# A change to a kernel

A Trainium2 kernel in raw Bass. Each change is traced through the code before it is run; then its result is given, and at the end why.

## The inputs

From the reference program:

~~~python
kernel_name = 'mk_xattn_ffn_d1_seqx_r4_6bf2ae'
~~~

The reference program's inputs, by name, type and shape:

~~~text
x: float32 [32, 256, 256]
fside_BxSxS_0: float32 [32, 256, 256]
ctx_1024: float32 [32, 256, 256]
mask_Bx16xSxS_bk1: bool [32, 16, 256, 256]
L0_xattn_Wq: float32 [1024, 256]
L0_xattn_bq: float32 [1024]
L0_xattn_Wk: float32 [1024, 256]
L0_xattn_bk: float32 [1024]
L0_xattn_Wgk: float32 [1024, 256]
L0_xattn_bgk: float32 [1024]
L0_xattn_Wv: float32 [1024, 256]
L0_xattn_bv: float32 [1024]
L0_xattn_Wgv: float32 [1024, 256]
L0_xattn_bgv: float32 [1024]
L0_xattn_Wo: float32 [256, 1024]
L0_xattn_bo: float32 [256]
L0_ffn_kernel: bfloat16 [256, 256]
L0_ffn_input_scale: float32 [1]
L0_ffn_kernel_scale: float32 [1]
L0_ffn_bias: bfloat16 [256]
~~~

## The kernel

This version passes the check below. Parts that the changes do not touch are left out, as marked.

~~~python
from contextlib import ExitStack
import concourse.bass as bass
from concourse import mybir
F32 = mybir.dt.float32
F32R = mybir.dt.float32r
BF16 = mybir.dt.bfloat16
FP8E5 = mybir.dt.float8e5
U8 = mybir.dt.uint8
U32 = mybir.dt.uint32
ALU = mybir.AluOpType
ACT = mybir.ActivationFunctionType
AX_X = mybir.AxisListType.X
P = 128
B, S, D, H = 32, 256, 256, 16
DK = 64
NK = 2 * S
QT = S // P
DT = D // P
KT = NK // P
GH = 4
NG = H // GH
GW = GH * DK
SCORE_SCALE = -1.0 / DK ** 0.5
LN_EPS = 1e-5
MASK_WEIGHT = 2.0 ** 116
E4_MAGIC = 1.5 * 2.0 ** 20
E4_MIN_NORMAL = 2.0 ** -6
E4_OVERFLOW = 1.69e33
PLACES = {
    (1, "A"): ("wo_prev", 0), (6, "B"): ("xq_prev", 0), (7, "B"): ("ff_prev", 0), (11, "A"): ("zt_next", 0),
    (0, "A"): ("k0", 1), (0, "B"): ("q", 1), (2, "A"): ("k1", 1), (2, "B"): ("v0", 1), (3, "A"): ("v1", 1),
    (4, "A"): ("k0", 2), (4, "B"): ("q", 2), (5, "A"): ("k1", 2), (6, "A"): ("v0", 2), (7, "A"): ("v1", 2),
    (8, "A"): ("k0", 3), (8, "B"): ("q", 3), (9, "A"): ("k1", 3), (9, "B"): ("v0", 3), (10, "A"): ("v1", 3),
    (12, "A"): ("k0", 0), (12, "B"): ("q", 0), (13, "A"): ("k1", 0), (14, "A"): ("v0", 0), (15, "A"): ("v1", 0),
}
SLOT_ORDER = [(h, place) for h in range(H) for place in "AB"]
PROLOGUE = [("zt_next", 0), ("q", 0), ("k0", 0), ("k1", 0), ("v0", 0), ("v1", 0)]
PREV = ("wo_prev", "xq_prev", "ff_prev")
FIRST_PLACE = (0, "A")
def chunks_of(first, last):
    def kept(place, chunk):
        kind, group = chunk
        if first and kind in PREV:
            return False
        return not (last and (kind == "zt_next" or place[0] >= 12))
    return {place: PLACES[place] for place in SLOT_ORDER if place in PLACES and kept(place, PLACES[place])}
FIRST = list(chunks_of(True, False).values())
STEADY = list(chunks_of(False, False).values())
KV = ("k0", "k1", "v0", "v1")
K_KINDS = ("k0", "k1")
V_KINDS = ("v0", "v1")
ZQ = ("zt_next", "q")
assert (H - 1, "B") not in PLACES
def count_before(b, kinds):
    per = sum(kind in kinds for kind, _ in STEADY)
    head = sum(kind in kinds for kind, _ in PROLOGUE)
    if isinstance(b, int) and b == 0:
        return head
    return per * b + (head + sum(kind in kinds for kind, _ in FIRST) - per)
ALL_KINDS = KV + ZQ + PREV
TAIL_AT = count_before(B - 1, ALL_KINDS) + len(chunks_of(False, True))
TOTAL_CHUNKS = TAIL_AT + len(PREV)
KV_TURN = {chunk: i % 2 for i, chunk in enumerate(chunk for chunk in STEADY if chunk[0] in KV)}
class Chunks:
    def __init__(self, b, first=False, last=False):
        self.b, self.at = b, chunks_of(first, last)
        self.order = list(self.at)
    def before(self, place, kinds=ALL_KINDS):
        n = sum(self.at[p][0] in kinds for p in self.order[:self.order.index(place)])
        return count_before(self.b, kinds) + n
    def through(self, kind, group, kinds=ALL_KINDS):
        for p in self.order:
            if self.at[p] == (kind, group):
                return self.before(p, kinds) + 1
        raise KeyError(kind)
def xattn_ffn_kernel(nc, x, side_t, ctx_t, mask, wq_t, bq, wk_t, bk, wgk_t, bgk, wv_t, bv, wgv_t, bgv,
                     wo_t, bo, ffn_w, s_in, s_k, ffn_bias, out):
    with ExitStack() as ctx:
        def sb(name, shape, dt):
            return ctx.enter_context(nc.sbuf_tensor(name, shape, dt))
        def psum(name, shape, dt=F32):
            return ctx.enter_context(nc.psum_tensor(name, shape, dt))
        def sem(name):
            return ctx.enter_context(nc.semaphore(name))
# ... lines 85 to 87 left out
        wo_sb = sb("wo_sb", [P, H * DK // P, D], F32)
# ... lines 89 to 101 left out
        xbo = sb("xbo", [P, QT, D], F32)
        zt_hi = sb("zt_hi", [P, DT, S], F32R)
        zt_lo = sb("zt_lo", [P, DT, S], F32R)
        o_t = sb("o_t", [P, H // 2, S], F32)
# ... lines 106 to 117 left out
        q_hh = sb("q_hh", [P, 2, GH, S], F32R)
        q_lo = sb("q_lo", [P, 2, GH, S], F32R)
        k_hl = sb("k_hl", [P, 2, GH, NK], F32R)
        v_hl = sb("v_hl", [P, 2, KT, GH, 2 * DK], F32R)
        mask_sb = sb("mask_sb", [P, 2, GH * QT * S], U8)
        k_split = sb("k_split", [P, 2, NK], F32R)
        kv_out = sb("kv_out", [P, 2, 512], F32)
        zq_out = sb("zq_out", [P, 512], F32)
        probs = sb("probs", [P, 2, QT, NK], F32)
        pt_hi = sb("pt_hi", [P, 2, KT, S], F32R)
        pt_lo = sb("pt_lo", [P, 2, KT, S], F32R)
        neg_max = sb("neg_max", [P, 2, QT], F32)
        sums = sb("sums", [P, 2, QT], F32)
        recips = sb("recips", [P, 2, QT], F32)
        o_lo = sb("o_lo", [DK, S], F32)
        ps_scores = psum("ps_scores", [P, 2, QT, NK])
        ps_pt = psum("ps_pt", [P, 2, 2, S])
        ps_o = psum("ps_o", [P, 512])
        ps_misc = psum("ps_misc", [P, 512])
        w_loaded = [sem("w_loaded0"), sem("w_loaded1")]
        w_split = sem("w_split")
        w_hi_done = sem("w_hi_done")
        consts_loaded = sem("consts_loaded")
        wo_loaded = sem("wo_loaded")
        ident_zero = sem("ident_zero")
        ident_done = sem("ident_done")
        consts_done = sem("consts_done")
        ffn_chain = sem("ffn_chain")
        prep_chain = sem("prep_chain")
        zeros_done = sem("zeros_done")
        mask_loaded = [sem("mask_loaded0"), sem("mask_loaded1")]
# ... lines 149 to 156 left out
        misc_free = sem("misc_free")
# ... lines 158 to 165 left out
        olo_done = sem("olo_done")
        o_done = sem("o_done")
# ... lines 168 to 178 left out
        bn_y = sem("bn_y")
        mv_y = sem("mv_y")
        var_y = sem("var_y")
        rstd_y = sem("rstd_y")
# ... lines 183 to 188 left out
        QUANT_STEPS = 5
        K_PLACES = 16 * 4
# ... lines 191 to 193 left out
        block = ctx.enter_context(nc.Block())
        waits_passed = {e: sem(f"waits_passed_{e}") for e in ("sp", "pool", "dve")}
        def wait_apart(engine, name, semaphore, value):
            engine.wait_ge(semaphore, value)
            engine.sem_inc(waits_passed[name], 1)
        @block.sync
        def _(sp):
            def load_mask(b, n):
                if not (isinstance(b, int) and b == 0 and n < 2):
                    wait_apart(sp, "sp", scores_done, H * b + GH * (n - 1))
                src = one(mask, b).rearrange("o p n -> (o p) n")
                sp.dma_start(mask_sb[:, n % 2, :],
                             src[:, n * GH * QT * S:(n + 1) * GH * QT * S]).then_inc(mask_loaded[n % 2], 16)
            def one(ap, b):
                return ap[b:b + 1] if isinstance(b, int) else ap[bass.ds(b, 1)]
            def load_x(b):
                sp.dma_start(x_sb[:], one(x, b).rearrange("o (t p) d -> p (o t) d", p=P)).then_inc(x_loaded, 16)
            def load_side(b):
                sp.dma_start(side_raw[:],
                             one(side_t, b).rearrange("o (t p) k -> p (o t) k", p=P)).then_inc(side_loaded, 16)
            def load_ctx(b):
                sp.dma_start(scr_b[:].rearrange("p (t k) -> p t k", t=DT),
                             one(ctx_t, b).rearrange("o (t p) k -> p (o t) k", p=P)).then_inc(ctx_loaded, 16)
            def load_weight(i):
                n = names[i]
                if i >= 2:
                    sp.wait_ge(w_split, i - 1)
                sp.dma_start(stage[i % 2].rearrange("p (t n) -> p t n", t=DT),
                             w_src[n].rearrange("(t p) n -> p t n", p=P)).then_inc(w_loaded[i % 2], 16)
            def place_keys(kind, n, kv_through):
                wait_apart(sp, "sp", kv_ready, kv_through)
                for e in range(2):
                    k = k_hl[:, n % 2, 2 * int(kind[1]) + e, :]
                    own, other = slice(e * DK, (e + 1) * DK), slice((1 - e) * DK, (2 - e) * DK)
                    sp.dma_start(k[own].bitcast(F32), k_split[own, 0, :].bitcast(F32)).then_inc(k_placed, 16)
                    sp.dma_start(k[other].bitcast(F32), k_split[own, 1, :].bitcast(F32)).then_inc(k_placed, 16)
# ... lines 230 to 235 left out
            load_mask(0, 1)
            sp.dma_start(wo_sb[:], wo_t.rearrange("(t p) n -> p t n", p=P)).then_inc(wo_loaded, 16)
            for i in range(2, len(names)):
                load_weight(i)
            place_keys("k0", 0, 1)
            place_keys("k1", 0, 2)
            def store(b):
                wait_apart(sp, "sp", out_done, b + 1)
                sp.dma_start(one(out, b).rearrange("o (t p) d -> p (o t) d", p=P), y[:]).then_inc(out_stored, 16)
            def batch(b, first=False, last=False):
                c = Chunks(b, first, last)
                for h in range(H):
                    if h == 0:
                        if not first:
                            load_mask(b, 1)
                        if not last:
                            wait_apart(sp, "sp", kv_split, 2 * (b + 1))
                            load_side(b + 1)
                    if h == 2:
                        load_mask(b, 2)
                    if h == 3 and not last:
                        wait_apart(sp, "sp", xbo_done, b + 1)
                        load_x(b + 1)
                    if h == 6:
                        if not last:
                            if not first:
                                wait_apart(sp, "sp", xq_done, b)
                            load_ctx(b + 1)
                        load_mask(b, 3)
                    if h == 9 and not first:
                        store(b - 1)
                    if h == 10 and not last:
                        load_mask(b + 1, 0)
                    kind, n = c.at.get((h, "A"), ("", 0))
                    if kind in K_KINDS:
                        place_keys(kind, n, c.before((h, "A"), KV) + 1)
            batch(0, first=True)
            with sp.Fori(1, B - 1) as b:
                batch(b)
            batch(B - 1, last=True)
            store(B - 1)
            sp.wait_ge(out_stored, 16 * B)
        @block.gpsimd
        def _(pool):
            for dst, src in (
                (qk_bias[:, 0, :], bq),
                (qk_bias[:, 1, :], bk),
                (qk_bias[:, 2, :], bgk),
                (bo_rows[:], bo.rearrange("(o n) -> o n", o=1).broadcast_to([P, D])),
                (fb_rows[:], ffn_bias.rearrange("(o n) -> o n", o=1).broadcast_to([P, D])),
                (s_in_col, s_in.rearrange("(o n) -> o n", o=1).broadcast_to([P, 1])),
                (s_k_col, s_k.rearrange("(o n) -> o n", o=1).broadcast_to([P, 1])),
                (xq[:].rearrange("p (t n) -> p t n", t=DT), ffn_w.rearrange("(t p) n -> p t n", p=P)),
                (v_bias[:, 0, :], bv.rearrange("(o n) -> o n", o=1).broadcast_to([P, H * DK])),
                (v_bias[:, 1, :], bgv.rearrange("(o n) -> o n", o=1).broadcast_to([P, H * DK])),
            ):
                nc.gpsimd.dma_start(dst, src).then_inc(consts_loaded, 16)
            nc.gpsimd.memset(minus_half[:], -0.5)
            nc.gpsimd.memset(ident[:], 0.0).then_inc(ident_zero, 1)
            pool.wait_ge(ident_zero, 1)
            nc.gpsimd.affine_select(out=ident[:], in_=ident[:], compare_op=ALU.not_equal, fill=1.0, base=0,
                                    pattern=[[-1, P]], channel_multiplier=1).then_inc(ident_done, 1)
            def rstd_of(which, mv_ready, var_ready, rstd_ready, n):
                wait_apart(pool, "pool", mv_ready, QT * n)
                nc.gpsimd.tensor_scalar(var_eps[:, which, :], mv[:, which, :, 1], 1.0, LN_EPS,
                                        ALU.mult, ALU.add).then_inc(var_ready, 1)
                pool.wait_ge(var_ready, n)
                nc.gpsimd.tensor_tensor(rstd[:, which, :], var_eps[:, which, :], minus_half[:],
                                        ALU.pow).then_inc(rstd_ready, 1)
            def split_rows(n, part):
                loaded = (side_loaded, ctx_loaded)[part]
                raw = (side_raw[:], scr_b[:].rearrange("p (t k) -> p t k", t=DT))[part]
                keys = slice(part * S, (part + 1) * S)
                wait_apart(pool, "pool", loaded, 16 * n)
                nc.gpsimd.tensor_scalar(kv_hi[:, :, keys], raw, 1.0, 0.0, ALU.mult, ALU.add).then_inc(kvhi_done, 1)
                pool.wait_ge(kvhi_done, 2 * (n - 1) + part + 1)
                nc.gpsimd.tensor_tensor(kv_lo[:, :, keys], raw, kv_hi[:, :, keys].bitcast(F32),
                                        ALU.subtract).then_inc(kv_split, 1)
            def copy_x(b):
                pool.wait_ge(z_done, QT * (b + 1))
                for t in range(QT):
                    i = nc.gpsimd.tensor_tensor(xbo[:, t, :], x_sb[:, t, :], bo_rows[:], ALU.add)
                i.then_inc(xbo_done, 1)
            def split_chunk(kind, n, copied, before, k_before):
                src = kv_out[:, KV_TURN[kind, n], :]
                r = n % 2
                if kind in K_KINDS:
                    hi, lo = k_split[:, 0, :], k_split[:, 1, :]
                else:
                    half = int(kind[1])
                    v = v_hl[:, r, 2 * half:2 * half + 2, :, :].rearrange("p k h d -> p (k h) d")
                    src = src.rearrange("p (k d) -> p k d", d=DK)
                    hi, lo = v[:, :, 0:DK], v[:, :, DK:2 * DK]
                wait_apart(pool, "pool", misc_free, copied)
                if kind in K_KINDS and not (isinstance(k_before, int) and k_before == 0):
                    wait_apart(pool, "pool", k_placed, K_PLACES * k_before)
                nc.gpsimd.tensor_scalar(hi, src, 1.0, 0.0, ALU.mult, ALU.add).then_inc(kv_hi_part, 1)
                pool.wait_ge(kv_hi_part, before + 1)
                nc.gpsimd.tensor_tensor(lo, src, hi.bitcast(F32), ALU.subtract).then_inc(kv_ready, 1)
            def norm(g):
                wait_apart(pool, "pool", recip_done, g + 1)
                for t in range(QT):
                    nc.gpsimd.tensor_scalar(probs[:, slot_of(g), t, :], probs[:, slot_of(g), t, :],
                                            recips[:, slot_of(g), t:t + 1], 1.0,
                                            ALU.mult, ALU.mult).then_inc(norm_done, 1)
            def scale_quant_in(b):
                wait_apart(pool, "pool", z2_done, QT * (b + 1))
                nc.gpsimd.tensor_scalar(scr_a[:], z2[:], rs_in_col, 1.0, ALU.mult, ALU.mult).then_inc(v_done, 1)
            def finish(b, ff_freed):
                pool.wait_ge(misc_free, ff_freed)
                for t in range(QT):
                    nc.gpsimd.tensor_tensor(f1[:, t, :], f1[:, t, :], fb_rows[:], ALU.add).then_inc(f2_done, 1)
                pool.wait_ge(f2_done, QT * (b + 1))
                nc.gpsimd.tensor_tensor(y[:], y[:], f1[:], ALU.add).then_inc(out_done, 1)
            rstd_of(1, mv_x, var_x, rstd_x, 1)
            split_rows(1, 0)
            split_rows(1, 1)
            pool.wait_ge(consts_done, 1)
            for j, (kind, n) in enumerate(PROLOGUE[2:]):
                split_chunk(kind, n, j + 3, j, j)
            slot = [0]
            def slot_of(g):
                return slot[0]
            def batch(b, first=False, last=False):
                c = Chunks(b, first, last)
                def split_at(place):
                    if c.at.get(place, ("",))[0] in KV:
                        split_chunk(*c.at[place], c.before(place) + 1, c.before(place, KV), c.before(place, K_KINDS))
                for h in range(H):
                    split_at((h - 1, "B"))
                    if not (last and h == H - 1):
                        slot[0] = (h + 1) % 2
                        norm(H * b + h + 1)
                    split_at((h, "A"))
                    if h == 2:
                        if not first:
                            rstd_of(0, mv_y, var_y, rstd_y, b)
                        copy_x(b)
                    if h == 3 and not first:
                        scale_quant_in(b - 1)
                    if h == 7 and not last:
                        rstd_of(1, mv_x, var_x, rstd_x, b + 2)
                    if h == 8 and not first:
                        finish(b - 1, Chunks(b, first, last).through("ff_prev", 0))
                    if h == 10 and not last:
                        pool.wait_ge(misc_full, Chunks(b, first, last).through("v1", 3))
                        split_rows(b + 2, 0)
                    if h == 11 and not last:
                        split_rows(b + 2, 1)
            norm(0)
            batch(0, first=True)
            with pool.Fori(1, B - 1) as b:
                batch(b)
            batch(B - 1, last=True)
            rstd_of(0, mv_y, var_y, rstd_y, B)
            scale_quant_in(B - 1)
            finish(B - 1, TOTAL_CHUNKS)
        @block.tensor
        def _(pe):
            mm = nc.tensor.matmul
            def split_product(dst, a_hi, a_lo, b_hi, b_lo):
                n = 0
                for t in range(DT):
                    for a, c in ((a_hi, b_hi), (a_lo, b_hi), (a_hi, b_lo)):
                        n += 1
                        last = mm(dst, a(t), c(t), start=(n == 1), stop=(n == 3 * DT))
                return last
            def chunk(c, place, first=False):
                kind, n = c.at[place]
                start = c.before(place)
                pe.wait_ge(misc_free, start)
                if kind == "q":
                    pe.wait_ge(zq_ready, c.before(place, ZQ))
                if kind == "k0" and n == 0:
                    pe.wait_ge(kv_split, 2 * (c.b + 2))
                run_chunk(kind, n, c.b).then_inc(misc_full, 1)
            def run_chunk(kind, n, b):
                if kind == "q":
                    for p in range(GH // 2):
                        cols = slice((n * GH // 2 + p) * P, (n * GH // 2 + p + 1) * P)
                        last = split_product(ps_misc[:, p * S:(p + 1) * S],
                                             lambda t: w_hi["q"][:, t, cols], lambda t: w_lo["q"][:, t, cols],
                                             lambda t: zt_hi[:, t, :], lambda t: zt_lo[:, t, :])
                elif kind in ("k0", "k1"):
                    p = n * GH // 2 + int(kind[1])
                    cols = slice(p * P, (p + 1) * P)
                    for w, keys in (("k", slice(0, S)), ("gk", slice(S, NK))):
                        last = split_product(ps_misc[:, keys],
                                             lambda t: w_hi[w][:, t, cols], lambda t: w_lo[w][:, t, cols],
                                             lambda t: kv_hi[:, t, keys], lambda t: kv_lo[:, t, keys])
                elif kind in ("v0", "v1"):
                    half = int(kind[1])
                    w = ("v", "gv")[half]
                    cols = slice(n * GW, (n + 1) * GW)
                    for i in range(2):
                        keys = slice((2 * half + i) * P, (2 * half + i + 1) * P)
                        dst = ps_misc[:, i * GW:(i + 1) * GW]
                        last = split_product(dst, lambda t: kv_hi[:, t, keys], lambda t: kv_lo[:, t, keys],
                                             lambda t: w_hi[w][:, t, cols], lambda t: w_lo[w][:, t, cols])
                elif kind == "zt_next":
                    pe.wait_ge(z_done, QT * (b + 2))
                    last = transpose_z()
                elif kind == "wo_prev":
                    pe.wait_ge(wo_loaded, 16)
                    pe.wait_ge(o_done, H * b)
                    for t in range(QT):
                        for p in range(H // 2):
                            last = mm(ps_misc[:, t * D:(t + 1) * D], o_t[:, p, t * P:(t + 1) * P], wo_sb[:, p, :],
                                      start=(p == 0), stop=(p == H // 2 - 1))
                elif kind == "xq_prev":
                    pe.wait_ge(xq_done, b)
                    dst = ps_misc[:, 0:256].bitcast(BF16)
                    for t in range(DT):
                        for q in range(QT):
                            last = nc.tensor.transpose(dst[:, t * S + q * P:t * S + (q + 1) * P],
                                                       xq[:, q * D + t * P:q * D + (t + 1) * P], ident_bf[:])
                elif kind == "ff_prev":
                    for q in range(QT):
                        for t in range(DT):
                            last = mm(ps_misc[:, q * D:(q + 1) * D], xq_t[:, t, q * P:(q + 1) * P], ffn_q[:, t, :],
                                      start=(t == 0), stop=(t == DT - 1))
                return last
            def transpose_z():
                for t in range(DT):
                    for q in range(QT):
                        last = nc.tensor.transpose(ps_misc[:, t * S + q * P:t * S + (q + 1) * P],
                                                   scr_a[:, q * D + t * P:q * D + (t + 1) * P], ident[:])
                return last
            def scores(h, g, free=True):
                n, i = h // GH, h % GH
                if free:
                    pe.wait_ge(exp_done, QT * (g - 1))
                for t in range(QT):
                    dst = ps_scores[:, h % 2, t, :]
                    rows = slice(t * P, (t + 1) * P)
                    mm(dst, q_hh[:, n % 2, i, rows], k_hl[:, n % 2, i, :], start=True, stop=False)
                    mm(dst, q_lo[:, n % 2, i, rows], k_hl[:, n % 2, i, :], start=False, stop=False)
                    m = mask_sb[:, n % 2, (i * QT + t) * S:(i * QT + t + 1) * S].bitcast(FP8E5)
                    last = mm(dst[:, 0:S], mask_weight[:], m, start=False, stop=True)
                last.then_inc(scores_done, 1)
            def transposes(h, g, first=False):
                pe.wait_ge(norm_done, QT * (g + 1))
                for k in range(2):
                    if not first:
                        pe.wait_ge(ptlo_done, 2 * g - 1 + k)
                    for j in range(2):
                        for t in range(QT):
                            kt = 2 * k + j
                            last = nc.tensor.transpose(ps_pt[:, k, j, t * P:(t + 1) * P],
                                                       probs[:, h % 2, t, kt * P:(kt + 1) * P], ident[:])
                    last.then_inc(pt_full, 1)
            def outputs(h, g, first=False):
                pe.wait_ge(ptlo_done, 2 * (g + 1))
                if not first:
                    pe.wait_ge(o_done, g)
                n, i = h // GH, h % GH
                for kt in range(KT):
                    for pt in (pt_hi, pt_lo):
                        last = mm(ps_o[:, 0:S], v_hl[:, n % 2, kt, i, :], pt[:, h % 2, kt, :],
                                  start=(kt == 0 and pt is pt_hi), stop=(kt == KT - 1 and pt is pt_lo))
                last.then_inc(o_full, 1)
# ... lines 497 to 500 left out
            for j, (kind, n) in enumerate(PROLOGUE[1:]):
                pe.wait_ge(misc_free, j + 1)
                pe.wait_ge(w_split, {"q": 1, "k0": 3, "k1": 3, "v0": 4, "v1": 5}[kind])
                if kind == "q":
                    pe.wait_ge(zq_ready, 1)
# ... lines 506 to 514 left out
            def batch(b, first=False, last=False):
                c = Chunks(b, first, last)
                def do(place):
                    if place in c.at:
                        chunk(c, place)
                for h in range(H):
                    g = H * b + h
                    ahead = h + 2
                    if not (last and ahead >= H):
                        nxt = ahead // GH % NG
                        if ahead % GH == 0:
                            bb = b + ahead // H
                            pe.wait_ge(mask_loaded[nxt % 2], 16 * (2 * bb + nxt // 2 + 1))
                            pe.wait_ge(zq_ready, c.through("q", nxt, ZQ))
                            pe.wait_ge(k_placed, K_PLACES * c.through("k0", nxt, K_KINDS))
                        if ahead % GH == 2:
                            if ahead == 2:
                                if not first:
                                    pe.wait_ge(k_placed, K_PLACES * count_before(b, K_KINDS))
                            else:
                                pe.wait_ge(k_placed, K_PLACES * c.through("k1", nxt, K_KINDS))
                        scores(ahead % H, g + 2)
                    do((h, "A"))
                    transposes(h, g, first and h == 0)
                    if not (first and h == 0):
                        if (h - 1) % GH == 0:
                            n = (h - 1) // GH
                            if n > 0:
                                pe.wait_ge(kv_ready, c.through("v1", n, KV))
                        outputs((h - 1) % H, g - 1, first and h == 1)
                    do((h, "B"))
# ... lines 546 to 550 left out
            for j, kind in enumerate(PREV):
                pe.wait_ge(misc_free, TAIL_AT + j)
                run_chunk(kind, 0, B).then_inc(misc_full, 1)
        @block.scalar
        def _(act):
            def copy_out(kind, n):
# ... lines 557 to 570 left out
                return last
            def chunk(kind, n, before, kv_before, zq_before, b, early=False):
                if kind in V_KINDS:
                    return
                act.wait_ge(misc_full, before + 1)
                if kind in KV:
                    if not (early and kv_before < 2):
                        act.wait_ge(kv_ready, kv_before - 1)
                    copy_out(kind, n).then_inc(misc_free, 1)
                elif kind in ZQ:
                    if not (early and zq_before < 1):
                        act.wait_ge(zq_ready, zq_before)
                    copy_out(kind, n).then_inc(misc_free, 1)
                elif kind == "xq_prev":
                    nc.scalar.copy(xq_t[:].rearrange("p t s -> p (t s)"),
                                   ps_misc[:, 0:256].bitcast(BF16)).then_inc(misc_free, 1)
                elif kind == "ff_prev":
                    nc.scalar.activation(f1[:].rearrange("p t d -> p (t d)"), ps_misc[:], ACT.Copy,
                                         scale=ss_col).then_inc(misc_free, 1)
            def exps(h, g, free=True):
                act.wait_ge(min_done, g + 1)
                if free:
                    act.wait_ge(pt_full, 2 * (g - 1))
                for t in range(QT):
                    nc.scalar.activation(probs[:, h % 2, t, :], ps_scores[:, h % 2, t, :], ACT.Exp,
                                         bias=neg_max[:, h % 2, t:t + 1], scale=-1.0,
                                         accum_out=sums[:, h % 2, t:t + 1]).then_inc(exp_done, 1)
            def pt_his(h, g, free=True):
                for k in range(2):
                    act.wait_ge(pt_full, 2 * g + k + 1)
                    if free and k == 0:
                        act.wait_ge(o_full, g - 1)
                    nc.scalar.copy(pt_hi[:, h % 2, 2 * k:2 * k + 2, :], ps_pt[:, k, :, :]).then_inc(pthi_done, 1)
            def o_los(g, first=False):
                act.wait_ge(o_full, g + 1)
                if not first:
                    act.wait_ge(o_done, g)
                nc.scalar.copy(o_lo[:], ps_o[DK:P, 0:S]).then_inc(olo_done, 1)
            for j, (kind, n) in enumerate(PROLOGUE):
                if j == 1:
                    act.wait_ge(consts_done, 1)
                kv, zq = (sum(k in kinds for k, _ in PROLOGUE[:j]) for kinds in (KV, ZQ))
                chunk(kind, n, j, kv, zq, 0, early=True)
            exps(0, 0, free=False)
            def batch(b, first=False, last=False):
                c = Chunks(b, first, last)
                def do(place):
                    if place in c.at:
                        chunk(*c.at[place], c.before(place), c.before(place, KV), c.before(place, ZQ), b)
                for h in range(H):
                    g = H * b + h
                    if not (first and h < 2):
                        o_los(g - 2, first and h == 2)
                    if not (last and h == H - 1):
                        exps((h + 1) % H, g + 1, free=not (first and h == 0))
                    do((h, "A"))
                    pt_his(h, g, free=not (first and h < 2))
                    do((h, "B"))
            batch(0, first=True)
            with act.Fori(1, B - 1) as b:
                batch(b)
            batch(B - 1, last=True)
            o_los(H * B - 2)
            o_los(H * B - 1)
            for j, kind in enumerate(PREV):
                if kind != "wo_prev":
                    chunk(kind, 0, TAIL_AT + j, 0, 0, B)
        @block.vector
        def _(dve):
            V = nc.vector
            def e4m3fn(v, t, dst, n, halves=(0, 1)):
                base = QUANT_STEPS * n - QUANT_STEPS
                def step(i, ins):
                    ins.then_inc(quant_chain, 1)
                    dve.wait_ge(quant_chain, base + i)
                if 0 in halves:
                    step(1, V.tensor_scalar(t.bitcast(U32), v.bitcast(U32), 0x7F800000, None, ALU.bitwise_and))
                    step(2, V.tensor_scalar(t, t, E4_MIN_NORMAL, E4_MAGIC, ALU.max, ALU.mult))
                    step(3, V.tensor_tensor(v, v, t, ALU.add))
                if 1 not in halves:
                    return None
                step(4, V.tensor_tensor(v, v, t, ALU.subtract))
                step(5, V.scalar_tensor_tensor(out=t, in0=v, scalar=E4_OVERFLOW, in1=v, op0=ALU.mult, op1=ALU.mult))
                return V.scalar_tensor_tensor(out=dst, in0=t, scalar=0.0, in1=v, op0=ALU.mult, op1=ALU.add)
            def split_chunk(kind, n, copied, before):
                twice = []
                if kind == "q":
                    hh = q_hh[:, n % 2].rearrange("p (a e) s -> p e a s", e=2)
                    ql = q_lo[:, n % 2].rearrange("p (a e) s -> p e a s", e=2)
                    src = zq_out[:].rearrange("p (a s) -> p a s", s=S)
                    parts = []
                    for e in range(2):
                        own, other = slice(e * DK, (e + 1) * DK), slice((1 - e) * DK, (2 - e) * DK)
                        parts.append((hh[own, e], ql[own, e], src[own]))
                        twice.append((hh[other, e], src[own]))
                else:
                    parts = [(zt_hi[:].rearrange("p t s -> p (t s)"), zt_lo[:].rearrange("p t s -> p (t s)"), zq_out[:])]
                dve.wait_ge(misc_free, copied)
                for hi, _, src in parts:
                    last = V.tensor_copy(hi, src)
                last.then_inc(zq_hi_part, 1)
                for hi, src in twice:
                    V.tensor_copy(hi, src)
                dve.wait_ge(zq_hi_part, before + 1)
                for hi, lo, src in parts:
                    last = V.tensor_tensor(lo, src, hi.bitcast(F32), ALU.subtract)
                last.then_inc(zq_ready, 1)
            def moments(which, src, bn_ready, mv_ready, n):
                for t in range(QT):
                    V.bn_stats(stats[:, which, t, :], src[:, t, :]).then_inc(bn_ready, 1)
                for t in range(QT):
                    wait_apart(dve, "dve", bn_ready, QT * (n - 1) + t + 1)
                    V.bn_aggr(mv[:, which, t, :], stats[:, which, t, :]).then_inc(mv_ready, 1)
            def normalise(which, dst, src, done):
                for t in range(QT):
                    V.tensor_scalar(dst[:, t * D:(t + 1) * D], src[:, t, :], mv[:, which, t, 0:1],
                                    rstd[:, which, t:t + 1], ALU.subtract, ALU.mult).then_inc(done, 1)
            def copy_values(kind, n, before, kv_before):
                cols = slice(n * GW, (n + 1) * GW)
                dve.wait_ge(misc_full, before + 1)
                dve.wait_ge(kv_ready, kv_before - 1)
                bias = v_bias[:, int(kind[1]):int(kind[1]) + 1, cols].broadcast_to([P, 2, GW])
                V.tensor_tensor(kv_out[:, KV_TURN[kind, n], :].rearrange("p (k c) -> p k c", c=GW),
                                ps_misc[:].rearrange("p (k c) -> p k c", c=GW), bias, ALU.add).then_inc(misc_free, 1)
            def chunk(kind, n, before, zq_before, kv_before, b):
                if kind in ZQ:
                    split_chunk(kind, n, before + 1, zq_before)
                elif kind in V_KINDS:
                    copy_values(kind, n, before, kv_before)
                elif kind == "wo_prev":
                    dve.wait_ge(misc_full, before + 1)
                    dve.wait_ge(xbo_done, b)
                    if not (isinstance(b, int) and b == 1):
                        dve.wait_ge(out_stored, 16 * (b - 1))
                    V.tensor_tensor(y[:].rearrange("p t d -> p (t d)"), ps_misc[:],
                                    xbo[:].rearrange("p t d -> p (t d)"), ALU.add).then_inc(misc_free, 1)
                    dve.wait_ge(misc_free, before + 1)
                    moments(0, y, bn_y, mv_y, b)
            def mins(h, g):
                dve.wait_ge(scores_done, g + 1)
                V.tensor_reduce(neg_max[:, h % 2, :], ps_scores[:, h % 2, :, :], AX_X, ALU.min).then_inc(min_done, 1)
            def recip(h, g):
                dve.wait_ge(exp_done, QT * (g + 1))
                V.reciprocal(recips[:, h % 2, :], sums[:, h % 2, :]).then_inc(recip_done, 1)
            def pt_los(h, g):
                for k in range(2):
                    dve.wait_ge(pthi_done, 2 * g + k + 1)
                    V.tensor_tensor(pt_lo[:, h % 2, 2 * k:2 * k + 2, :], ps_pt[:, k, :, :],
                                    pt_hi[:, h % 2, 2 * k:2 * k + 2, :].bitcast(F32),
                                    ALU.subtract).then_inc(ptlo_done, 1)
            def o_adds(h, g):
                dve.wait_ge(olo_done, g + 1)
                e = h % 2
                V.tensor_tensor(o_t[e * DK:(e + 1) * DK, h // 2, :], ps_o[0:DK, 0:S], o_lo[:],
                                ALU.add).then_inc(o_done, 1)
            dve.wait_ge(x_loaded, 16)
            moments(1, x_sb, bn_x, mv_x, 1)
            V.memzero(q_lo[:].rearrange("p a b c -> p (a b c)").bitcast(F32)).then_inc(zeros_done, 1)
            dve.wait_ge(rstd_x, 1)
            normalise(1, scr_a, x_sb, z_done)
            dve.wait_ge(ident_done, 1)
            V.tensor_copy(ident_bf[:], ident[:])
            V.tensor_scalar(mask_weight[:], ident[:], MASK_WEIGHT, None, ALU.mult).then_inc(prep_chain, 1)
            dve.wait_ge(consts_loaded, 16 * 10)
            chain = [1]
            def link(ins):
                chain[0] += 1
                ins.then_inc(prep_chain, 1)
                dve.wait_ge(prep_chain, chain[0])
            link(V.tensor_scalar(qk_bias[:, 0, :], qk_bias[:, 0, :], SCORE_SCALE, None, ALU.mult))
            link(V.reciprocal(scales[:, 2:4], scales[:, 0:2]))
            link(V.tensor_tensor(ss_col, s_in_col, s_k_col, ALU.mult))
            v_w = xbo[:].rearrange("p a b -> p (a b)")
            t_w = y[:].rearrange("p a b -> p (a b)")
            link(V.tensor_scalar(v_w, xq[:], rs_k_col, None, ALU.mult))
            e4m3fn(v_w, t_w, ffn_q[:].rearrange("p t n -> p (t n)"), 1).then_inc(consts_done, 1)
            def split_weight(i):
                n = names[i]
                scale = SCORE_SCALE if n == "q" else 1.0
                raw = stage[i % 2]
                hi = w_hi[n][:].rearrange("p t n -> p (t n)")
                dve.wait_ge(w_loaded[i % 2], 16 * (i // 2 + 1))
                V.tensor_scalar(hi, raw, scale, None, ALU.mult).then_inc(w_hi_done, 1)
                dve.wait_ge(w_hi_done, i + 1)
                V.scalar_tensor_tensor(out=w_lo[n][:].rearrange("p t n -> p (t n)"), in0=raw, scalar=scale,
                                       in1=hi.bitcast(F32), op0=ALU.mult, op1=ALU.subtract).then_inc(w_split, 1)
# ... lines 757 to 764 left out
            recip(0, 0)
            def quantise(b, half):
                if half == 0:
                    dve.wait_ge(v_done, b)
                last = e4m3fn(scr_a[:], scr_b[:], xq[:], b + 1, (half,))
                if half == 1:
                    last.then_inc(xq_done, 1)
            def normalise_y(b):
                dve.wait_ge(rstd_y, b)
                normalise(0, z2, y, z2_done)
            def batch(b, first=False, last=False):
                c = Chunks(b, first, last)
                def do(place):
                    if place in c.at:
                        chunk(*c.at[place], c.before(place), c.before(place, ZQ), c.before(place, KV), b)
                for h in range(H):
                    g = H * b + h
                    if not (first and h < 2):
                        o_adds((h - 2) % H, g - 2)
                    if not (last and h == H - 1):
                        recip((h + 1) % H, g + 1)
                    if not (last and h >= H - 2):
                        mins((h + 2) % H, g + 2)
                    do((h, "A"))
                    pt_los(h, g)
                    do((h, "B"))
                    if h == 3 and not first:
                        normalise_y(b)
                    if h in (4, 5) and not first:
                        quantise(b, h - 4)
                    if h == 6 and not last:
                        dve.wait_ge(x_loaded, 16 * (b + 2))
                        moments(1, x_sb, bn_x, mv_x, b + 2)
                    if h == 8 and not last:
                        dve.wait_ge(rstd_x, b + 2)
                        normalise(1, scr_a, x_sb, z_done)
            batch(0, first=True)
            with dve.Fori(1, B - 1) as b:
                batch(b)
            batch(B - 1, last=True)
            o_adds(H - 2, H * B - 2)
            o_adds(H - 1, H * B - 1)
            chunk("wo_prev", 0, TAIL_AT, 0, 0, B)
            normalise_y(B)
            quantise(B, 0)
            quantise(B, 1)
def kernel(**inputs):
    import numpy as np
    import concourse.bacc as bacc
    from concourse.bass_utils import run_bass_kernel_spmd
    a = {k: np.asarray(v) for k, v in inputs.items()}
    w = {k[len("L0_xattn_"):]: v for k, v in a.items() if k.startswith("L0_xattn_")}
    m = a["mask_Bx16xSxS_bk1"].reshape(B, H, QT, P, S).transpose(0, 3, 1, 2, 4).reshape(B, P, H * QT * S)
    def columns(name):
        return w[name].reshape(-1, P).T
    arrays = {
        "x": a["x"],
        "side_t": a["fside_BxSxS_0"].transpose(0, 2, 1),
# ... lines 823 to 832 left out
    args = [nc.dram_tensor(k, v.shape, mybir.dt.from_np(v.dtype), kind="ExternalInput").ap()
            for k, v in arrays.items()]
    args.append(nc.dram_tensor("out_dram", (B, S, D), F32, kind="ExternalOutput").ap())
# ... lines 836 to 839 left out
~~~

## The check

Each version is built for the chip and then run in the instruction-level simulator with its race detector on. The run must end, and the outputs must be finite and agree with the reference within bounds. A version can fail by a data race, a semaphore race, a deadlock, NaN or inf, wrong values, a read of memory that it has not written, or a refusal by the build. The simulator fills memory that was never written with NaN and refuses most reads of bytes that still belong to an earlier tile.

## Change 1, to the kernel above

~~~diff
--- before.py
+++ after.py
@@ -27,16 +27,17 @@
 E4_MIN_NORMAL = 2.0 ** -6
 E4_OVERFLOW = 1.69e33
 PLACES = {
-    (1, "A"): ("wo_prev", 0), (6, "B"): ("xq_prev", 0), (7, "B"): ("ff_prev", 0), (11, "A"): ("zt_next", 0),
-    (0, "A"): ("k0", 1), (0, "B"): ("q", 1), (2, "A"): ("k1", 1), (2, "B"): ("v0", 1), (3, "A"): ("v1", 1),
-    (4, "A"): ("k0", 2), (4, "B"): ("q", 2), (5, "A"): ("k1", 2), (6, "A"): ("v0", 2), (7, "A"): ("v1", 2),
-    (8, "A"): ("k0", 3), (8, "B"): ("q", 3), (9, "A"): ("k1", 3), (9, "B"): ("v0", 3), (10, "A"): ("v1", 3),
-    (12, "A"): ("k0", 0), (12, "B"): ("q", 0), (13, "A"): ("k1", 0), (14, "A"): ("v0", 0), (15, "A"): ("v1", 0),
+    (0, "A"): ("k0", 1), (0, "B"): ("q", 1), (1, "A"): ("k1", 1), (1, "B"): ("wo0_prev", 0),
+    (2, "A"): ("wo1_prev", 0), (2, "B"): ("v0", 1), (3, "A"): ("v1", 1),
+    (4, "A"): ("k0", 2), (4, "B"): ("q", 2), (5, "A"): ("k1", 2), (5, "B"): ("v0", 2), (6, "A"): ("v1", 2),
+    (7, "A"): ("xq_prev", 0), (7, "B"): ("k0", 3), (8, "A"): ("q", 3), (8, "B"): ("v0", 3),
+    (9, "A"): ("k1", 3), (9, "B"): ("v1", 3), (10, "A"): ("ff_prev", 0), (11, "A"): ("zt_next", 0),
+    (12, "A"): ("q", 0), (12, "B"): ("k0", 0), (13, "A"): ("k1", 0), (14, "A"): ("v0", 0), (15, "A"): ("v1", 0),
 }
 SLOT_ORDER = [(h, place) for h in range(H) for place in "AB"]
 PROLOGUE = [("zt_next", 0), ("q", 0), ("k0", 0), ("k1", 0), ("v0", 0), ("v1", 0)]
-PREV = ("wo_prev", "xq_prev", "ff_prev")
-FIRST_PLACE = (0, "A")
+WO = ("wo0_prev", "wo1_prev")
+PREV = WO + ("xq_prev", "ff_prev")
 def chunks_of(first, last):
     def kept(place, chunk):
         kind, group = chunk
@@ -257,18 +258,20 @@
                         wait_apart(sp, "sp", xbo_done, b + 1)
                         load_x(b + 1)
                     if h == 6:
+                        load_mask(b, 3)
+                    if h == 8:
                         if not last:
                             if not first:
                                 wait_apart(sp, "sp", xq_done, b)
                             load_ctx(b + 1)
-                        load_mask(b, 3)
-                    if h == 9 and not first:
+                    if h == 14 and not first:
                         store(b - 1)
                     if h == 10 and not last:
                         load_mask(b + 1, 0)
-                    kind, n = c.at.get((h, "A"), ("", 0))
-                    if kind in K_KINDS:
-                        place_keys(kind, n, c.before((h, "A"), KV) + 1)
+                    for place in ((h, "A"), (h, "B")):
+                        kind, n = c.at.get(place, ("", 0))
+                        if kind in K_KINDS:
+                            place_keys(kind, n, c.before(place, KV) + 1)
             batch(0, first=True)
             with sp.Fori(1, B - 1) as b:
                 batch(b)
@@ -366,16 +369,16 @@
                     if not (last and h == H - 1):
                         slot[0] = (h + 1) % 2
                         norm(H * b + h + 1)
+                    if h == 3 and not first:
+                        rstd_of(0, mv_y, var_y, rstd_y, b)
                     split_at((h, "A"))
                     if h == 2:
-                        if not first:
-                            rstd_of(0, mv_y, var_y, rstd_y, b)
                         copy_x(b)
-                    if h == 3 and not first:
+                    if h == 4 and not first:
                         scale_quant_in(b - 1)
-                    if h == 7 and not last:
+                    if h == 8 and not last:
                         rstd_of(1, mv_x, var_x, rstd_x, b + 2)
-                    if h == 8 and not first:
+                    if h == 12 and not first:
                         finish(b - 1, Chunks(b, first, last).through("ff_prev", 0))
                     if h == 10 and not last:
                         pool.wait_ge(misc_full, Chunks(b, first, last).through("v1", 3))
@@ -435,13 +438,13 @@
                 elif kind == "zt_next":
                     pe.wait_ge(z_done, QT * (b + 2))
                     last = transpose_z()
-                elif kind == "wo_prev":
+                elif kind in WO:
                     pe.wait_ge(wo_loaded, 16)
                     pe.wait_ge(o_done, H * b)
-                    for t in range(QT):
-                        for p in range(H // 2):
-                            last = mm(ps_misc[:, t * D:(t + 1) * D], o_t[:, p, t * P:(t + 1) * P], wo_sb[:, p, :],
-                                      start=(p == 0), stop=(p == H // 2 - 1))
+                    t = WO.index(kind)
+                    for p in range(H // 2):
+                        last = mm(ps_misc[:, t * D:(t + 1) * D], o_t[:, p, t * P:(t + 1) * P], wo_sb[:, p, :],
+                                  start=(p == 0), stop=(p == H // 2 - 1))
                 elif kind == "xq_prev":
                     pe.wait_ge(xq_done, b)
                     dst = ps_misc[:, 0:256].bitcast(BF16)
@@ -619,21 +622,20 @@
                         chunk(*c.at[place], c.before(place), c.before(place, KV), c.before(place, ZQ), b)
                 for h in range(H):
                     g = H * b + h
-                    if not (first and h < 2):
-                        o_los(g - 2, first and h == 2)
                     if not (last and h == H - 1):
                         exps((h + 1) % H, g + 1, free=not (first and h == 0))
                     do((h, "A"))
                     pt_his(h, g, free=not (first and h < 2))
+                    if not (first and h == 0):
+                        o_los(g - 1, first and h == 1)
                     do((h, "B"))
             batch(0, first=True)
             with act.Fori(1, B - 1) as b:
                 batch(b)
             batch(B - 1, last=True)
-            o_los(H * B - 2)
             o_los(H * B - 1)
             for j, kind in enumerate(PREV):
-                if kind != "wo_prev":
+                if kind not in WO:
                     chunk(kind, 0, TAIL_AT + j, 0, 0, B)
         @block.vector
         def _(dve):
@@ -697,15 +699,17 @@
                     split_chunk(kind, n, before + 1, zq_before)
                 elif kind in V_KINDS:
                     copy_values(kind, n, before, kv_before)
-                elif kind == "wo_prev":
+                elif kind in WO:
+                    t = WO.index(kind)
                     dve.wait_ge(misc_full, before + 1)
                     dve.wait_ge(xbo_done, b)
-                    if not (isinstance(b, int) and b == 1):
+                    if t == 0 and not (isinstance(b, int) and b == 1):
                         dve.wait_ge(out_stored, 16 * (b - 1))
-                    V.tensor_tensor(y[:].rearrange("p t d -> p (t d)"), ps_misc[:],
-                                    xbo[:].rearrange("p t d -> p (t d)"), ALU.add).then_inc(misc_free, 1)
-                    dve.wait_ge(misc_free, before + 1)
-                    moments(0, y, bn_y, mv_y, b)
+                    V.tensor_tensor(y[:, t, :], ps_misc[:, t * D:(t + 1) * D], xbo[:, t, :],
+                                    ALU.add).then_inc(misc_free, 1)
+                    if t == QT - 1:
+                        dve.wait_ge(misc_free, before + 1)
+                        moments(0, y, bn_y, mv_y, b)
             def mins(h, g):
                 dve.wait_ge(scores_done, g + 1)
                 V.tensor_reduce(neg_max[:, h % 2, :], ps_scores[:, h % 2, :, :], AX_X, ALU.min).then_inc(min_done, 1)
@@ -779,32 +783,32 @@
                         chunk(*c.at[place], c.before(place), c.before(place, ZQ), c.before(place, KV), b)
                 for h in range(H):
                     g = H * b + h
-                    if not (first and h < 2):
-                        o_adds((h - 2) % H, g - 2)
                     if not (last and h == H - 1):
                         recip((h + 1) % H, g + 1)
                     if not (last and h >= H - 2):
                         mins((h + 2) % H, g + 2)
                     do((h, "A"))
                     pt_los(h, g)
+                    if not (first and h == 0):
+                        o_adds((h - 1) % H, g - 1)
                     do((h, "B"))
                     if h == 3 and not first:
                         normalise_y(b)
-                    if h in (4, 5) and not first:
-                        quantise(b, h - 4)
-                    if h == 6 and not last:
+                    if h in (5, 6) and not first:
+                        quantise(b, h - 5)
+                    if h == 7 and not last:
                         dve.wait_ge(x_loaded, 16 * (b + 2))
                         moments(1, x_sb, bn_x, mv_x, b + 2)
-                    if h == 8 and not last:
+                    if h == 9 and not last:
                         dve.wait_ge(rstd_x, b + 2)
                         normalise(1, scr_a, x_sb, z_done)
             batch(0, first=True)
             with dve.Fori(1, B - 1) as b:
                 batch(b)
             batch(B - 1, last=True)
-            o_adds(H - 2, H * B - 2)
             o_adds(H - 1, H * B - 1)
-            chunk("wo_prev", 0, TAIL_AT, 0, 0, B)
+            for t, kind in enumerate(WO):
+                chunk(kind, 0, TAIL_AT + t, 0, 0, B)
             normalise_y(B)
             quantise(B, 0)
             quantise(B, 1)
~~~

### Trace

1. Hunks, in order.
 - `PLACES`, `WO`, `PREV`: chunk order on `ps_misc`; `wo_prev` becomes `wo0_prev` at (1,B) and `wo1_prev` at (2,A); `FIRST_PLACE` goes.
 - SP: `load_ctx` moves to h=8, `store` to h=14; keys are placed for B places too (`k_hl`, `k_placed`).
 - Pool: `rstd_of(0)` moves to h=3 before `split_at`; `copy_x` stays at h=2 (`xbo`); `scale_quant_in` moves to 4, `rstd_of(1)` to 8, `finish` to 12.
 - PE: each `wo` chunk covers one `t` half of `ps_misc`, reading all `o_t`.
 - ACT: `o_los` lag 1 instead of 2, after `pt_his`.
 - DVE: `wo` halves into `y`; `o_adds` lag 1, after `pt_los`; quantise at 5 and 6, moments at 7, normalise at 9.

2. Counts. The steady order is k0 1, q 1, k1 1, wo0, wo1, v0 1, v1 1, k0 2, q 2, k1 2, v0 2, v1 2, xq, k0 3, q 3, v0 3, k1 3, v1 3, ff, zt, q 0, k0 0, k1 0, v0 0, v1 0: 25 chunks. KV chunks number 16, so `KV_TURN` stays alternating across batches, and the prologue's k0, k1, v0, v1 get turns 0, 1, 0, 1. `TAIL_AT` and `TOTAL_CHUNKS` derive from `PREV`, now four. Removed `FIRST_PLACE` is not used in any printed line; some lines are left out, so no more can be said.

3. Do keys, queries and values come in time? PE at h=2 needs q 1 and k0 1 (places 0B, 0A); h=6 needs group 2 (4A, 4B); h=10 needs k0 3 (7B) and q 3 (8A); h=14 needs q 0 (12A) and k0 0 (12B). k1 is needed at h=4, 8, 12: places 1A, 5A, 9A. Outputs need v1 at h=5, 9, 13: places 3A, 6A, 9B. All precede. SP's new loop over both places covers 7B and 12B, so `k_placed` reaches its 64 per chunk.

4. Is a ring slot overwritten early? v0 2 runs at 5B, and outputs(3) was issued at h=4; v0 3 runs at 8B, just behind outputs(7) on PE at h=8. The Trainium skill's TensorE page states that matmuls start and complete in program order, so `misc_full` from the v0 chunk covers outputs(7), and Pool's split waits on `misc_free` behind it. k0 3 overwrites heads 4 and 5, whose scores ran at h=2 and 3. q 3 at 8A overwrites heads 4 to 7, last scored at h=5. These close.

5. Waiting cycles? SP at h=8 waits `xq_done` b, which DVE gives at h=6 after Pool's `scale_quant_in` at h=4; k0 3 was placed by SP at h=7. Pool's `finish` at h=12 waits for ff_prev at 10A. `store` at h=14 follows it. DVE's wait `out_stored, 16 * (b - 1)` at 1B needs store(b-2), which SP issued in batch b-1. `outputs(h-1)` waits `o_done` g, given by the `o_adds` that DVE runs one head earlier. ACT's `o_los(g-1)` at head h waits on outputs issued by PE at the same head, ahead of `do((h, "B"))`. No cycle appears.

6. `o_t` has one buffer: `o_t = sb("o_t", [P, H // 2, S], F32)`. Does each wo chunk still read the previous batch? Take b=1, g=16.
 - PE at h=0: outputs(15, 15); DVE at h=0: `o_adds(15)`, so `o_done` reaches 16.
 - PE at h=1: scores(3), k1 1, transposes(1), then `outputs((h - 1) % H, g - 1, ...)`, that is head 0 with its count 16, raising `o_full` to 17; only then `do((h, "B"))`, wo0.
 - ACT at h=1: `o_los(g - 1, ...)` waits `o_full` 17 and gives `olo_done` 17.
 - DVE at h=1: `pt_los(1)`, then `o_adds(0, 16)`, waiting only `dve.wait_ge(olo_done, g + 1)`, and writes `o_t[0:64, 0, :]`.
 - PE's wo0 waits `misc_free`, `wo_loaded` and `pe.wait_ge(o_done, H * b)` = 16, already met, then reads `o_t[:, 0, 0:128]`.
 Does anything hold `o_adds(0)` until wo0 has read? Its wait comes from outputs(0), which stands before wo0 on PE. Does anything hold wo0 until after the write? `o_done` 16 does not include it, and the `misc_free` needed is k1's, from ACT. The write and the read are unordered in both directions.

7. wo1 at (2,A) is worse. It waits for wo0's `misc_free`, which DVE gives in `do((1, "B"))`, after `o_adds(0)` in DVE order. On the schedule as written, wo1 therefore follows the overwrite of head 0 and reads `o_t[0:64, 0, 128:256]` holding batch 1's head 0 instead of batch 0's. The old placement was sound: wo_prev was issued at 1A, ahead of outputs(0) on PE, and the old `o_adds(0)` came at h=2.

8. `xbo`: `copy_x(b)` at Pool h=2 used to sit behind `rstd_of(0, mv_y, ...)`, whose wait on `mv_y` followed DVE's read of `xbo`. That call moved to h=3. Pool at h=2 now passes `norm(16b+3)`, waiting for recip(3), which DVE issues before `do((2, "A"))`; `split_at((2, "A"))` does nothing for wo1; `z_done` QT*(b+1) was met in the previous batch. So Pool's write to `xbo[:, 1, :]` and DVE's wo1 read `xbo[:, t, :]` with t=1 are unordered: a second race. The read of half 0 in wo0 precedes recip(3) on DVE.

9. The rest, briefly. `y` halves are written by DVE, and `moments` waits `misc_free, before + 1` after the second. `scr_b` is reloaded at SP h=8 only after `xq_done`. The wo halves open accumulation in turn, wo1 after wo0's `misc_free`, so clearing the bank's bits in between harms nothing, as the Trainium skill's PSUM page describes only bits being cleared, not data. `kv_hi` is rewritten at Pool h=10 behind `misc_full` through v1 3, which is the last KV reader of that batch. `copy_out` is left out and unchanged.

10. Weighing: batch 0 has no PREV chunks and should run. In batch 1 the first fault met is wo0's read of `o_t` against `o_adds(0)`, unordered on every schedule; the `xbo` race follows at h=2. Wrong values from wo1 would also result, but the race detector should stop the run before the outputs are compared. A data race is forecast, with wrong values the runner-up.

Verdict before the run: it fails with a data race (chance of passing: 3 in 100).

### Result

The version failed with a data race.

~~~text
RaceCondition: Single-core race (core 0)
WRITE(o_t) without proper synchronization with prior op READ(o_t) which is PE instruction #745, but this WRITE is only synchronized with PE instructions through #744.
Prior Instruction I-2012 :  PE Matmult wait:S[o_done]>=R[PE_tmp_1881] out=[dt.float32@ps_misc_set:[[512, 128], [1, 256]]] in=[dt.float32@wo_sb_set:[[2048, 128], [1, 256]], dt.float32@o_t_set:[[2048, 128], [1, 128]]] start_tensor_calc=True stop_tensor_calc=False tile_size=(128, 128) tile_position=(0, 0) 
Current Instruction I-4902 : DVE TensorTensor wait:S[olo_done]>=R[DVE_tmp_4889] out=[dt.float32@o_t_set:[[2048, 64], [1, 256]]] in=[dt.float32@ps_o_set:[[512, 64], [1, 256]], dt.float32@o_lo_set:[[256, 64], [1, 256]]] op=AluOpType.add  update:S[o_done]++1
~~~

## Trying a fix

Step 6 found this: PE instruction #745, I-2012, is wo0's first matmul reading `o_t`; DVE's I-4902 is `o_adds`, covered by `olo_done` only through #744. Both halves need places ahead of outputs(0); this also cures the faults of steps 7 and 8.

~~~diff
--- before.py
+++ after.py
@@ -28,6 +28,6 @@
 E4_OVERFLOW = 1.69e33
 PLACES = {
-    (0, "A"): ("k0", 1), (0, "B"): ("q", 1), (1, "A"): ("k1", 1), (1, "B"): ("wo0_prev", 0),
-    (2, "A"): ("wo1_prev", 0), (2, "B"): ("v0", 1), (3, "A"): ("v1", 1),
+    (0, "A"): ("k0", 1), (0, "B"): ("wo0_prev", 0), (1, "A"): ("wo1_prev", 0), (1, "B"): ("q", 1),
+    (2, "A"): ("k1", 1), (2, "B"): ("v0", 1), (3, "A"): ("v1", 1),
     (4, "A"): ("k0", 2), (4, "B"): ("q", 2), (5, "A"): ("k1", 2), (5, "B"): ("v0", 2), (6, "A"): ("v1", 2),
     (7, "A"): ("xq_prev", 0), (7, "B"): ("k0", 3), (8, "A"): ("q", 3), (8, "B"): ("v0", 3),
~~~

On PE wo0 now follows outputs(15) and wo1 precedes outputs(0), so `olo_done` orders `o_adds(0)` behind both reads. DVE's `xbo` reads precede recip(3), which holds `copy_x`. q 1 at 1B still precedes scores(4), and k1 1 at 2A precedes scores(6). wo0's `o_done` wait is met by `o_adds(15)` before DVE's (0,B). KV and ZQ orders stay. Hidden faults in the moved Pool or SP calls remain the main risk. Chance of passing: 85 in 100.

The patched version passed the check.

The pass confirms the order of both wo halves ahead of the next overwrite of `o_t`; the patched version was not run on a chip. The patch cures the fault by program order, without an added wait. It gives up part of the change's chunk order: q 1 moves later, to (1,B), and k1 1 back to (2,A), and wo0's `o_done` wait is now met by an `o_adds(15)` of the same head.

## Why change 1 failed

A write to a reused buffer must be ordered after that buffer's last read, and in the code `olo_done` 17 covers outputs(0) and what PE issued before it, not what PE issues after it. Before the change, wo_prev at (1,A) preceded outputs(0) on PE, and DVE had waited its `misc_full` before `o_adds(0)` at h=2.

A chip would be harmed: wo1 needs wo0's `misc_free`, which DVE issues after `o_adds(0)`, so wo1 would read the new batch's head 0.

The trace in hindsight. Step 6 decided it, and step 7 holds on what the schedule would do to wo1. Recounting the 25 chunks, 16 KV chunks, `o_done` 16, `o_full` 17 and `olo_done` 17 agrees with the code. Step 1 is wrong in one phrase: a wo chunk does not read all of `o_t`, but every `p` with only its own columns, `o_t[:, p, t * P:(t + 1) * P]`.

The result settles the `o_t` race. The second fault, step 8's `copy_x` against wo1's read of `xbo`, follows from the code but is not run as a failure. The wrong values of step 7 were not seen, since the run stopped at the race.

To carry over. When a consumer of a single-buffered tensor is split or moved later, or its producer's lag shrinks, find the first overwrite of the next round and check that its wait comes from the last read or from something ordered after that read, not from an instruction issued before it.
